# A change to a kernel

A Trainium2 kernel in Tile. Each change is traced through the code before it is run; then its result is given, and at the end why.

## The inputs

The reference program's inputs, by name, type and shape:

~~~text
L0_attn_x: float32 [4, 2048, 256]
L0_attn_qkv_w: float32 [256, 768]
L0_attn_qkv_b: float32 [768]
L0_attn_out_w: float32 [256, 256]
L0_attn_out_b: float32 [256]
L0_ffn_gate_w: float32 [16, 256]
L0_ffn_gate_bias: float32 [16]
L0_ffn_w1: float32 [16, 192, 256]
L0_ffn_w2: float32 [16, 256, 192]
L0_ffn_w3: float32 [16, 192, 256]
L0_ffn_ws1: float32 [192, 256]
L0_ffn_ws2: float32 [256, 192]
L0_ffn_ws3: float32 [192, 256]
L0_c: float32 [4, 256]
L0_wmod: float32 [256, 1536]
~~~

## The kernel

This version passes the check below.

~~~python
from contextlib import ExitStack
import concourse.bass as bass
import concourse.tile as tile
from concourse import mybir
from concourse.masks import make_causal_mask, make_identity
from concourse._compat import with_exitstack
F32 = mybir.dt.float32
FR = mybir.dt.float32r
BF = mybir.dt.bfloat16
U32 = mybir.dt.uint32
I32 = mybir.dt.int32
AF = mybir.ActivationFunctionType
ALU = mybir.AluOpType
AX = mybir.AxisListType
P = 128
B, T, D = 4, 2048, 256
H, HD = 16, 16
NG = 4
BT = 512
NQ = T // BT
NB = B * NQ
E, I = 16, 192
EW = 2 * 2 * I + 2 * D
N = B * T
TT = 512
REG = N + TT
NT = (4 * N + E * (TT - 1)) // TT
VG = 4 * (HD + 1) + 16
SCALE = HD**-0.5
EPS = 1e-5
NEG = -1e30
class Background:
    def __init__(self):
        self.queue = []
        self.bank = 0
        self.pulled = 0
    def add(self, gen):
        self.queue.append(gen)
        if len(self.queue) == 1:
            self.ready()
    def ready(self):
        if self.queue:
            self.bank = next(self.queue[0])
    def pull(self, n=1, banks=99):
        used = 0
        while n > 0 and self.queue and used + self.bank <= banks:
            used += self.bank
            n -= 1
            self.pulled += 1
            try:
                self.bank = next(self.queue[0])
            except StopIteration:
                self.queue.pop(0)
                self.bank = 0
                self.ready()
        return used
    def drain(self, to=0):
        while len(self.queue) > to:
            self.pull(1)
@with_exitstack
def adaln_attention_moe(
    ctx: ExitStack,
    tc: tile.TileContext,
    x: bass.AP,
    qkv_w: bass.AP,
    qkv_b: bass.AP,
    out_w: bass.AP,
    out_b: bass.AP,
    gate_w: bass.AP,
    gate_bias: bass.AP,
    w_all: bass.AP,
    c: bass.AP,
    wmod: bass.AP,
    rope: bass.AP,
    before: bass.AP,
    small: bass.AP,
    out: bass.AP,
):
    nc = tc.nc
    PSUM = bass.MemoryType.PSUM
    const = ctx.enter_context(tc.tile_pool(name="const", bufs=1))
    dram = ctx.enter_context(tc.tile_pool(name="dram", bufs=1, space=bass.MemoryType.DRAM))
    ident = const.tile([P, P], F32, name="ident")
    make_identity(nc, ident)
    mhalf = const.tile([P, 4], F32, name="mhalf")
    nc.vector.memset(mhalf, -0.5)
    cT = const.tile([P, 2, B], F32, name="cT")
    nc.sync.dma_start(cT, c)
    gwT = const.tile([P, 2, E], F32, name="gwT")
    nc.sync.dma_start(gwT, gate_w)
    gbias = const.tile([P, E], F32, name="gbias")
    nc.sync.dma_start(gbias, gate_bias.partition_broadcast(P))
    bef = const.tile([P, E, E], F32, name="bef")
    nc.sync.dma_start(bef, before.partition_broadcast(P))
    sml = const.tile([P, 3, E], F32, name="sml")
    nc.sync.dma_start(sml, small.partition_broadcast(P))
    befb = const.tile([P, E, E], BF, name="befb")
    nc.vector.tensor_copy(befb, bef)
    iota, first, steps = (sml[:, k, :] for k in range(3))
    iota_p = const.tile([P, 1], F32, name="iota_p")
    nc.gpsimd.iota(iota_p, [[0, 1]], base=0, channel_multiplier=1, allow_small_or_imprecise_dtypes=True)
    earlier = const.tile([P, P], BF, name="earlier")
    nc.gpsimd.memset(earlier, 1.0)
    nc.gpsimd.affine_select(
        out=earlier, in_=earlier, compare_op=ALU.is_gt, fill=0.0, base=0,
        pattern=[[1, P]], channel_multiplier=-1,
    )
    ones = const.tile([P, P], BF, name="ones")
    nc.vector.memset(ones, 1.0)
    xs = dram.tile([E * REG, D], F32, name="xs")
    yd = dram.tile([NT * TT, D], F32, name="yd")
    with tc.tile_pool(name="zero", bufs=1) as zp:
        zeros = zp.tile([P, TT // P * D], F32, name="zeros")
        nc.vector.memset(zeros, 0.0)
        for e in range(E):
            nc.scalar.dma_start(
                xs[e * REG : e * REG + TT, :].rearrange("(p t) d -> p (t d)", p=P), zeros
            )
    mod = const.tile([P, 4, B], F32, name="mod")
    def gate(pool, g, name):
        sign = pool.tile(list(g.shape), F32, name=f"sign{name}")
        nc.vector.tensor_scalar(sign, g, 0.0, 2.0, ALU.is_ge, ALU.mult)
        nc.vector.tensor_scalar_add(sign, sign, -1.0)
        mag = pool.tile(list(g.shape), F32, name=f"mag{name}")
        nc.vector.tensor_scalar_mul(mag, g, -1.0)
        nc.vector.tensor_max(mag, mag, g)
        nc.vector.tensor_scalar_max(mag, mag, 0.25)
        nc.vector.tensor_mul(g, sign, mag)
    with tc.tile_pool(name="modw", bufs=1) as mw, tc.tile_pool(
        name="modp", bufs=1, space=PSUM
    ) as mp:
        wm = mw.tile([P, 2, 6 * D], F32, name="wm")
        nc.sync.dma_start(wm, wmod.rearrange("(k p) n -> p k n", p=P))
        sg = mw.tile([P, 2, B], F32, name="sg")
        nc.scalar.activation(sg, cT, AF.Sigmoid)
        nc.vector.tensor_mul(sg, sg, cT)
        pm = mp.tile([P, 4, B], F32, name="pm")
        for m in range(4):
            for k in range(2):
                nc.tensor.matmul(
                    pm[:, m, :],
                    lhsT=wm[:, k, m * P : (m + 1) * P],
                    rhs=sg[:, k, :],
                    start=(k == 0),
                    stop=(k == 1),
                )
        nc.vector.tensor_copy(mod, pm)
        nc.vector.tensor_scalar_add(mod[:, 2:4, :], mod[:, 2:4, :], 1.0)
        rows = mw.tile([B, 4, D], F32, name="rows")
        for m in range(4):
            pr = mp.tile([B, D], F32, name=f"pr{m}")
            for k in range(2):
                nc.tensor.matmul(
                    pr,
                    lhsT=sg[:, k, :],
                    rhs=wm[:, k, (2 + m) * D : (3 + m) * D],
                    start=(k == 0),
                    stop=(k == 1),
                )
            nc.vector.tensor_copy(rows[:, m, :], pr)
        nc.vector.tensor_scalar_add(rows[:, 2, :], rows[:, 2, :], 1.0)
        gate(mw, rows[:, 0, :], "a")
        gate(mw, rows[:, 3, :], "b")
        rowd = dram.tile([B, 4 * D], F32, name="rowd")
        nc.sync.dma_start(rowd, rows.rearrange("b m d -> b (m d)"))
    x1d = [dram.tile([P, 4 * D], F32, name=f"x1d{n}") for n in range(NB)]
    hTd = [dram.tile([P, 2 * BT], F32, name=f"hTd{n}") for n in range(NB)]
    rowx = const.tile([P, NB, 4, 4], U32, name="rowx")
    wts = const.tile([P, NB, 4, 4], F32, name="wts")
    run = const.tile([P, E], F32, name="run")
    nc.vector.tensor_copy(run, first)
    between = const.tile([1, 1], F32, name="between")
    def normalise(xb, pools, xn=None):
        mv = pools.tile([P, 4, 2], F32, tag="mv", name="mv")
        for t in range(4):
            st = pools.tile([P, 6], F32, tag="bst", name="bst")
            nc.vector.bn_stats(st, xb[:, t, :])
            nc.vector.bn_aggr(mv[:, t, :], st)
        yield 0
        rs = pools.tile([P, 4], F32, tag="rs", name="rs")
        nc.vector.tensor_scalar_add(rs, mv[:, :, 1], EPS)
        nc.gpsimd.tensor_tensor(rs, rs, mhalf, ALU.pow)
        yield 0
        if xn is None:
            xn = pools.tile([P, 4, D], F32, tag="xn", name="xn", bufs=1)
        for t in range(4):
            nc.vector.tensor_scalar(
                xn[:, t, :], xb[:, t, :], mv[:, t, 0:1], rs[:, t : t + 1], ALU.subtract, ALU.mult
            )
        return xn
    def transposed(rows, to, pools, psum, tag, evict):
        hT = pools.tile([P, 2, BT], F32, tag=to, name=to, bufs=1)
        for k in range(2):
            if k:
                yield 1
            pt = psum.tile([P, BT], F32, tag=tag, name="pt")
            for t in range(4):
                nc.tensor.transpose(
                    pt[:, t * P : (t + 1) * P], rows[:, t, k * P : (k + 1) * P], ident
                )
            evict(hT[:, k, :], pt, k)
        return hT
    def route(lg, tp):
        sc = tp.tile([P, 4, E], F32, tag="sc", name="sc")
        nc.scalar.activation(sc, lg, AF.Exp, scale=-1.0)
        yield 0
        nc.vector.tensor_scalar_add(sc, sc, 1.0)
        nc.vector.reciprocal(sc, sc)
        sb = tp.tile([P, 4, E], F32, tag="sb", name="sb")
        nc.vector.tensor_add(sb, sc, gbias.unsqueeze(1).to_broadcast([P, 4, E]))
        sg = sb.rearrange("p t (g e) -> p (t g) e", e=4)
        prs = tp.tile([P, 16, 6], F32, tag="prs", name="prs", bufs=1)
        nc.vector.tensor_add(prs[:, :, 0:3], sg[:, :, 0:3], sg[:, :, 1:4])
        nc.vector.tensor_add(prs[:, :, 3:5], sg[:, :, 0:2], sg[:, :, 2:4])
        nc.vector.tensor_add(prs[:, :, 5:6], sg[:, :, 0:1], sg[:, :, 3:4])
        gs = tp.tile([P, 4, 4], F32, tag="gs", name="gs")
        nc.vector.tensor_reduce(gs.rearrange("p t g -> p (t g)"), prs, AX.X, ALU.max)
        yield 0
        def ranks(v, k, allowed):
            full = [P, 4, k, k]
            other = v.unsqueeze(2).to_broadcast(full)
            own = v.unsqueeze(3).to_broadcast(full)
            eng = nc.gpsimd if k == E else nc.vector
            gt = tp.tile(full, BF, tag=f"gt{k}", name=f"gt{k}", bufs=1)
            nc.vector.tensor_tensor(gt, other, own, ALU.is_gt)
            eq = tp.tile(full, BF, tag=f"eq{k}", name=f"eq{k}", bufs=1)
            nc.vector.tensor_tensor(eq, other, own, ALU.is_equal)
            if k == E:
                yield 0
            eng.tensor_tensor(
                eq, eq, befb[:, :k, :k].unsqueeze(1).to_broadcast(full), ALU.mult
            )
            if k == E:
                yield 0
            eng.tensor_tensor(gt, gt, eq, ALU.add)
            if k == E:
                yield 0
            if allowed is not None:
                eng.tensor_tensor(gt, gt, allowed.unsqueeze(2).to_broadcast(full), ALU.mult)
            if k == E:
                yield 0
                yield 0
            rk = tp.tile([P, 4, k], F32, tag=f"rk{k}", name=f"rk{k}")
            nc.vector.tensor_reduce(rk, gt, AX.X, ALU.add)
            return rk
        rg = yield from ranks(gs, 4, None)
        am = tp.tile([P, 4, E], BF, tag="am", name="am")
        nc.vector.tensor_scalar(
            am.rearrange("p t (g e) -> p (t g) e", e=4),
            rg.rearrange("p t g -> p (t g)").unsqueeze(2).to_broadcast([P, 16, 4]),
            2.0,
            None,
            ALU.is_lt,
        )
        yield 0
        re = yield from ranks(sb, E, am)
        yield 0
        ch = tp.tile([P, 4, E], F32, tag="ch", name="ch")
        nc.vector.scalar_tensor_tensor(ch, re, 4.0, am, ALU.is_lt, ALU.mult)
        w = tp.tile([P, 4, E], F32, tag="w", name="w")
        nc.vector.tensor_mul(w, ch, sc)
        den = tp.tile([P, 4], F32, tag="den", name="den")
        nc.vector.tensor_reduce(den, w, AX.X, ALU.add)
        nc.vector.tensor_scalar_add(den, den, 1e-20)
        nc.vector.reciprocal(den, den)
        nc.vector.tensor_mul(w, w, den.unsqueeze(2).to_broadcast([P, 4, E]))
        nc.vector.tensor_scalar_mul(w, w, 2.5)
        yield 0
        return re, ch, w
    modbs = [None]
    def send(n, xp, tp, psum, tag):
        yield 0
        xb = xp.tile([P, 4, D], F32, tag="xs", name="xb")
        nc.sync.dma_start(xb.rearrange("p t d -> p (t d)"), x1d[n])
        for _ in range(3):
            yield 0
        if n % NQ == 0:
            modb = tp.tile([P, 2, D], F32, tag="modb", name="modb", bufs=1)
            nc.sync.dma_start(
                modb.rearrange("p m d -> p (m d)"), rowd[n // NQ, D : 3 * D].partition_broadcast(P)
            )
            modbs[0] = modb
        h = yield from normalise(xb, tp, xb)
        yield 0
        for m, op in ((1, ALU.mult), (0, ALU.add)):
            for t in (slice(0, 2), slice(2, 4)):
                nc.gpsimd.tensor_tensor(
                    h[:, t], h[:, t], modbs[0][:, m, :].unsqueeze(1).to_broadcast([P, 2, D]), op
                )
                yield 0
        yield 1
        def evict(to, pt, k):
            nc.scalar.copy(to, pt)
        hT = yield from transposed(h, "hT2", tp, psum, tag, evict)
        nc.sync.dma_start(hTd[n], hT.rearrange("p k t -> p (k t)"))
        yield 0
        yield 1
        lg = psum.tile([P, 4, E], F32, tag=tag, name="lg")
        for t in range(4):
            for k in range(2):
                nc.tensor.matmul(
                    lg[:, t, :],
                    lhsT=hT[:, k, t * P : (t + 1) * P],
                    rhs=gwT[:, k, :],
                    start=(k == 0),
                    stop=(k == 1),
                )
        re, ch, w = yield from route(lg, tp)
        chb = tp.tile([P, 4, E], BF, tag="chb", name="chb")
        nc.vector.tensor_copy(chb, ch)
        yield 0
        yield 1
        pk = psum.tile([P, 2, 4, E], F32, tag=tag, name="pk")
        for k, m in enumerate((earlier, ones)):
            nc.tensor.matmul(
                pk[:, k].rearrange("p t e -> p (t e)"),
                lhsT=m,
                rhs=chb.rearrange("p t e -> p (t e)"),
                start=True,
                stop=True,
            )
        pos = tp.tile([P, 4, E], F32, tag="pos", name="pos")
        for t in range(4):
            nc.vector.tensor_add(pos[:, t, :], pk[:, 0, t, :], run)
            nc.vector.tensor_add(run, run, pk[:, 1, t, :])
        full = [P, 4, 4, E]
        sel = tp.tile(full, F32, tag="sel", name="sel", bufs=1)
        nc.vector.tensor_tensor(
            sel,
            re.unsqueeze(2).to_broadcast(full),
            iota[:, :4].unsqueeze(1).unsqueeze(3).to_broadcast(full),
            ALU.is_equal,
        )
        nc.vector.tensor_mul(sel, sel, ch.unsqueeze(2).to_broadcast(full))
        yield 0
        for of, to in ((pos, rowx), (w, wts)):
            each = tp.tile(full, F32, tag="each", name="each", bufs=1)
            nc.vector.tensor_mul(each, sel, of.unsqueeze(2).to_broadcast(full))
            got = tp.tile([P, 4, 4], F32, tag="got", name="got", bufs=1)
            nc.vector.tensor_reduce(got, each, AX.X, ALU.add)
            nc.vector.tensor_copy(to[:, n], got)
        yield 0
        for t in range(4):
            for j in range(4):
                s_ = nc.gpsimd.indirect_dma_start(
                    out=xs[:, :],
                    out_offset=bass.IndirectOffsetOnAxis(ap=rowx[:, n, t, j : j + 1], axis=0),
                    in_=h[:, t, :],
                    in_offset=None,
                )
                tc.declare_no_dep(s_.ins, group="rows", reason="rows are distinct")
                tc.add_to_no_dep_group("rows", s_.ins)
                nc.gpsimd.memset(between, 0.0)
                if (t, j) != (3, 3):
                    yield 0
    qd = [dram.tile([2 * NG * P, BT], F32, name=f"qd{n}") for n in range(NB)]
    kd = [dram.tile([2 * NG * P, BT], F32, name=f"kd{n}") for n in range(NB)]
    vd = [dram.tile([P, NG, 4, VG], F32, name=f"vd{n}") for n in range(NB)]
    with ExitStack() as actx:
        acst = actx.enter_context(tc.tile_pool(name="acst", bufs=1))
        kvp = actx.enter_context(tc.tile_pool(name="kv", bufs=3))
        xp = actx.enter_context(tc.tile_pool(name="xa", bufs=1))
        tp = actx.enter_context(tc.tile_pool(name="ta", bufs=2))
        ep = actx.enter_context(tc.tile_pool(name="ea", bufs=5))
        psp = actx.enter_context(tc.tile_pool(name="ps", bufs=3, space=PSUM))
        pop = actx.enter_context(tc.tile_pool(name="po", bufs=1, space=PSUM))
        wps = actx.enter_context(tc.tile_pool(name="wps", bufs=1, space=PSUM))
        EN = mybir.EngineType
        actx.enter_context(tc.manual_schedule(engines={EN.PE, EN.Activation, EN.DVE, EN.Pool}))
        idb = acst.tile([P, P], BF, name="idb")
        nc.vector.tensor_copy(idb, ident)
        mask = acst.tile([P, 4, P], BF, name="mask")
        make_causal_mask(nc, mask[:, 0, :], NEG)
        for t in range(1, 4):
            nc.vector.tensor_copy(mask[:, t, :], mask[:, 0, :])
        pick = acst.tile([P, P], FR, name="pick")
        nc.vector.memset(pick.bitcast(F32), 0.0)
        for j in range(4):
            nc.vector.memset(pick[32 * j : 32 * j + 2, :].bitcast(F32), 1.0)
        wqkv = acst.tile([P, 2, 3 * D], F32, name="wqkv")
        nc.sync.dma_start(wqkv, qkv_w.rearrange("(k p) n -> p k n", p=P))
        bqkv = acst.tile([P, 3 * D], F32, name="bqkv")
        nc.sync.dma_start(bqkv, qkv_b.partition_broadcast(P))
        wo = acst.tile([P, 2, D], F32, name="wo")
        nc.sync.dma_start(wo, out_w)
        ob = acst.tile([P, D], F32, name="ob")
        nc.sync.dma_start(ob, out_b.partition_broadcast(P))
        rp = acst.tile([P, T // P, 2, 2, HD // 2], F32, name="rp")
        nc.sync.dma_start(rp, rope)
        mparts, mbs = [], []
        for n in range(2):
            t_ = acst.tile([P, 4, 4, 2 + NQ], F32, name=f"mparts{n}")
            nc.gpsimd.memset(t_, NEG)
            mparts.append(t_)
            t_ = acst.tile([P, 4, P], FR, name=f"mb{n}")
            nc.gpsimd.memset(t_.bitcast(F32), 0.0)
            mbs.append(t_)
        va_new = acst.tile([P, NG, 4, VG], F32, name="va")
        vh = va_new[:, :, :, : 4 * (HD + 1)].rearrange("p g t (h e) -> p g t h e", e=HD + 1)
        nc.gpsimd.memset(va_new, 0.0)
        for g in range(NG):
            nc.gpsimd.memset(vh[:, g, :, :, 0:1], 1.0)
        def prologue(n):
            b, qb = divmod(n, NQ)
            yield 0
            xb = xp.tile([P, 4, D], F32, tag="xp", name="xb")
            nc.sync.dma_start(xb, x[n * BT : (n + 1) * BT, :].rearrange("(t p) d -> p t d", p=P))
            for _ in range(3):
                yield 0
            xn = yield from normalise(xb, tp)
            yield 1
            def evict(to, pt, k):
                nc.scalar.activation(
                    to,
                    pt,
                    AF.Identity,
                    bias=mod[:, k, b : b + 1],
                    scale=mod[:, 2 + k, b : b + 1],
                )
            hT = yield from transposed(xn, "hT", tp, wps, "w", evict)
            high = tp.tile([P, 4, BT], FR, tag="high", name="high", bufs=1)
            low = tp.tile([P, 4, BT], FR, tag="low", name="low", bufs=1)
            rest = None
            def lower(cols, whole):
                nc.gpsimd.tensor_tensor(
                    low[:, :, cols], whole, high[:, :, cols].bitcast(F32), ALU.subtract
                )
            for t in range(4):
                lT = [hT[:, k, t * P : (t + 1) * P] for k in range(2)]
                yield 1
                pq = wps.tile([P, BT], F32, tag="w", name="pq")
                for k in range(2):
                    nc.tensor.matmul(
                        pq, lhsT=lT[k], rhs=wqkv[:, k, : 2 * D], start=(k == 0), stop=(k == 1)
                    )
                qk = tp.tile([P, 2 * D], F32, tag="qk", name="qk", bufs=1)
                nc.vector.tensor_add(qk, pq, bqkv[:, : 2 * D])
                yield 0
                if rest is not None:
                    lower(*rest)
                yield 1
                pv = wps.tile([P, D], F32, tag="w", name="pv")
                for k in range(2):
                    nc.tensor.matmul(
                        pv, lhsT=lT[k], rhs=wqkv[:, k, 2 * D :], start=(k == 0), stop=(k == 1)
                    )
                nc.vector.tensor_add(
                    vh[:, :, t, :, 1:],
                    pv.rearrange("p (g h e) -> p g h e", g=NG, e=HD),
                    bqkv[:, 2 * D :].rearrange("p (g h e) -> p g h e", g=NG, e=HD),
                )
                parts = qk.rearrange("p (h e two) -> p h e two", e=HD // 2, two=2)
                full = [P, 2 * H, 2, HD // 2]
                prod = []
                for s in range(2):
                    yield 0
                    r_ = tp.tile(full, F32, tag=f"r{s}", name=f"r{s}", bufs=1)
                    nc.gpsimd.tensor_tensor(
                        r_,
                        parts[:, :, :, s].unsqueeze(2).to_broadcast(full),
                        rp[:, qb * 4 + t, s].unsqueeze(1).to_broadcast(full),
                        ALU.mult,
                    )
                    prod.append(r_.rearrange("p h a e -> p h (a e)"))
                xr = prod[0]
                yield 0
                nc.gpsimd.tensor_tensor(xr, xr, prod[1], ALU.add)
                yield 0
                yield 1
                pt = wps.tile([P, 4, P], F32, tag="w", name="ptq")
                for c_ in range(4):
                    nc.tensor.transpose(
                        pt[:, c_, :],
                        xr[:, 8 * c_ : 8 * c_ + 8, :].rearrange("p h d -> p (h d)"),
                        ident,
                    )
                cols = slice(t * P, (t + 1) * P)
                nc.scalar.copy(high[:, :, cols], pt)
                whole = tp.tile([P, 4, P], F32, tag="whole", name="whole", bufs=1)
                nc.scalar.copy(whole, pt)
                rest = (cols, whole)
            yield 0
            lower(*rest)
            for c_ in range(4):
                yield 0
                to = (qd, kd)[c_ // 2][n].rearrange("(h part d) t -> part h d t", part=4, d=HD)
                to = to[:, 8 * (c_ % 2) : 8 * (c_ % 2) + 8]
                for part in range(4):
                    of = (high, low, *((high, low) if c_ < 2 else (low, high)))[part]
                    nc.sync.dma_start(to[part], of[:, c_, :].bitcast(F32))
            nc.sync.dma_start(vd[n], va_new)
        qts, kts, vas = {}, {}, {}
        def pairs(rows, g):
            return rows[2 * g * P : (2 * g + 2) * P, :].rearrange("(q p) t -> p q t", p=P)
        def load(i):
            n, g = divmod(i, NG)
            b, qb = divmod(n, NQ)
            qt = kvp.tile([P, 2, BT], FR, tag="qt", name="qt")
            nc.sync.dma_start(qt.bitcast(F32), pairs(qd[n], g))
            kt = kvp.tile([P, 2, T], FR, tag="kt", name="kt")
            va = kvp.tile([P, T // P, VG], F32, tag="vg", name="vg")
            for kb in range(qb + 1):
                m = b * NQ + kb
                nc.sync.dma_start(
                    kt[:, :, kb * BT : (kb + 1) * BT].bitcast(F32), pairs(kd[m], g)
                )
                nc.sync.dma_start(va[:, 4 * kb : 4 * kb + 4, :], vd[m][:, g])
            qts[i], kts[i], vas[i] = qt, kt, va
        mts = {}
        def row_max(i):
            n, g = divmod(i, NG)
            qb = n % NQ
            qt, kt = qts[i], kts[i]
            parts = mparts[i % 2]
            for q in range(2):
                def scores(ps, t, key, width, to, stop=True):
                    for half in range(2):
                        rows = slice(64 * half, 64 * half + 64)
                        nc.tensor.matmul(
                            ps[:, half, to : to + width],
                            lhsT=qt[rows, q, t * P : (t + 1) * P],
                            rhs=kt[rows, q, key : key + width],
                            start=True,
                            stop=stop,
                            skip_group_check=True,
                        )
                def best(ps, to, width):
                    nc.vector.tensor_reduce(to, ps[:, :, :width], AX.X, ALU.max)
                mine = parts[:, 2 * q : 2 * q + 2]
                for kb in range(qb):
                    for t in range(4):
                        yield 0
                        ps = psp.tile([P, 2, BT], F32, tag="s", name="ps")
                        scores(ps, t, kb * BT, BT, 0)
                        best(ps, mine[:, :, t, 2 + kb], BT)
                yield 0
                ps = psp.tile([P, 2, BT], F32, tag="s", name="ps")
                for t in range(4):
                    scores(ps, t, qb * BT + t * P, P, t * P, stop=False)
                for half in range(2):
                    nc.tensor.matmul(
                        ps[:, half, :],
                        lhsT=idb,
                        rhs=mask.rearrange("p t k -> p (t k)"),
                        start=False,
                        stop=True,
                        skip_group_check=True,
                    )
                nc.vector.tensor_reduce(
                    mine[:, :, :, 0],
                    ps.rearrange("p h (t k) -> p h t k", k=P),
                    AX.X,
                    ALU.max,
                )
                for t in range(1, 4):
                    yield 0
                    ps = psp.tile([P, 2, BT], F32, tag="s", name="ps")
                    scores(ps, t, qb * BT, t * P, 0)
                    best(ps, mine[:, :, t, 1], t * P)
            yield 0
            negm = tp.tile([P, 2, 2, 4], F32, tag="negm", name="negm")
            nc.vector.tensor_reduce(
                negm.rearrange("p q h t -> p (q h) t"),
                parts[:, :, :, : 2 + qb],
                AX.X,
                ALU.max,
                negate=True,
            )
            mb = mbs[i % 2].rearrange("p t (h q e) -> p q h t e", h=2, q=2)
            for q in range(2):
                nc.vector.tensor_copy(mb[:, q, :, :, 0], negm[:, q])
                nc.vector.tensor_sub(mb[:, q, :, :, 1], negm[:, q], mb[:, q, :, :, 0].bitcast(F32))
            yield 1
            pm = wps.tile([P, BT], F32, tag="w", name="pmx")
            for t in range(4):
                nc.tensor.transpose(
                    pm[:, t * P : (t + 1) * P], mbs[i % 2][:, t, :].bitcast(F32), ident
                )
            mt = tp.tile([P, BT], FR, tag="mt", name="mt")
            nc.scalar.copy(mt, pm)
            mts[i] = mt
        def max_pieces(i):
            return 8 * (i // NG % NQ + 1)
        atoks = {}
        def divided(i, osb):
            n, g = divmod(i, NG)
            yield 1
            if g == 0:
                while n and n - 1 not in turned:
                    ends.pull(1)
                atoks[n] = tp.tile([P, 4, D], F32, tag="atok", name="atok", bufs=1)
            pt = wps.tile([P, 4, P], F32, tag="w", name="pot")
            for t in range(4):
                nc.tensor.transpose(pt[:, t, :], osb[:, t * P : (t + 1) * P], ident)
            each = pt.rearrange("p t (j e) -> p t j e", e=32)
            rl = tp.tile([P, 4, 4], F32, tag="rl", name="rl")
            nc.vector.reciprocal(rl, each[:, :, :, 0])
            nc.vector.tensor_tensor(
                atoks[n][:, :, 64 * g : 64 * g + 64].rearrange("p t (j e) -> p t j e", e=HD),
                each[:, :, :, 1 : HD + 1],
                rl.unsqueeze(3).to_broadcast([P, 4, 4, HD]),
                ALU.mult,
            )
            if g == NG - 1:
                ends.add(finish(n))
        turned, gates = set(), {}
        def finish(n):
            b = n // NQ
            yield 0
            if n % NQ == 0:
                garow = tp.tile([P, 2 * H, 2, HD // 2], F32, tag="r1", name="garow", bufs=1)
                garow = garow.rearrange("p h a e -> p (h a e)")[:, :D]
                nc.sync.dma_start(garow, rowd[b, :D].partition_broadcast(P))
                wog = tp.tile([P, 2, D], F32, tag="wog", name="wog", bufs=1)
                nc.gpsimd.tensor_tensor(
                    wog, wo, garow.unsqueeze(1).to_broadcast([P, 2, D]), ALU.mult
                )
                obg = tp.tile([P, D], F32, tag="obg", name="obg", bufs=1)
                nc.gpsimd.tensor_tensor(obg, ob, garow, ALU.mult)
                gates[0] = (wog, obg)
            wog, obg = gates[0]
            xb = xp.tile([P, 4, D], F32, tag="xf", name="xb")
            nc.sync.dma_start(xb, x[n * BT : (n + 1) * BT, :].rearrange("(t p) d -> p t d", p=P))
            yield 1
            def evict(to, pt, k):
                nc.scalar.copy(to, pt)
            aT = yield from transposed(atoks.pop(n), "aT", tp, wps, "w", evict)
            turned.add(n)
            halves = (slice(0, 2), slice(2, 4))
            for t in halves:
                yield 0
                nc.gpsimd.tensor_tensor(
                    xb[:, t], xb[:, t], obg.unsqueeze(1).to_broadcast([P, 2, D]), ALU.add
                )
            for t2 in range(2):
                yield 1
                ps = wps.tile([P, 2, D], F32, tag="w", name="pj")
                for t in range(2):
                    at = (2 * t2 + t) * P
                    for k in range(2):
                        nc.tensor.matmul(
                            ps[:, t, :],
                            lhsT=aT[:, k, at : at + P],
                            rhs=wog[:, k, :],
                            start=(k == 0),
                            stop=(k == 1),
                        )
                nc.vector.tensor_add(xb[:, halves[t2]], xb[:, halves[t2]], ps)
            nc.sync.dma_start(x1d[n], xb.rearrange("p t d -> p (t d)"))
            after.add(send(n, xp, tp, wps, "w"))
        ahead, maxes, over = Background(), Background(), Background()
        ends, after = Background(), Background()
        ahead.add(prologue(0))
        ahead.drain()
        PIECES = ahead.pulled
        ahead.pulled = 0
        load(0)
        load(1)
        maxes.add(row_max(0))
        maxes.drain()
        for n in range(1, NB):
            ahead.add(prologue(n))
        marks = [(0, 0), (8, 1), (30, 2), (70, 3), (126, 4.7), (160, 6), (320, 10), (480, 14), (540, 15)]
        def due(at):
            for (a0, v0), (a1, v1) in zip(marks, marks[1:]):
                if at <= a1:
                    return int(-(-PIECES * (v0 + (v1 - v0) * (at - a0) / (a1 - a0)) // 1))
            return PIECES * marks[-1][1]
        def weigh(step):
            i, k_, nkt, off, es, va, po = step
            if po is None:
                po = pop.tile([P, BT], F32, tag="po", name="po")
            for j in range(4):
                nc.tensor.matmul(
                    po[32 * j : 32 * j + 32, off:],
                    lhsT=va[:, k_, j * (HD + 1) : j * (HD + 1) + 32],
                    rhs=es[j // 2][:, j % 2, off:],
                    start=(k_ == 0),
                    stop=(k_ == nkt - 1),
                )
            if k_ == nkt - 1:
                osb = tp.tile([P, BT], F32, tag="osb", name="osb", bufs=1)
                nc.scalar.copy(osb, po)
                over.add(divided(i, osb))
            return po
        at = owed = 0
        for i in range(NB * NG):
            n, g = divmod(i, NG)
            b, qb = divmod(n, NQ)
            nkt = 4 * (qb + 1)
            if i + 2 < NB * NG:
                m = (i + 2) // NG
                ahead.pull(m * PIECES - ahead.pulled)
                load(i + 2)
            offs = [max(0, k_ - 4 * qb) * P for k_ in range(nkt)]
            share = [2.0 - off / BT for off in offs[: nkt - 2]]
            left = max_pieces(i + 1) if i + 1 < NB * NG else 0
            if left:
                maxes.add(row_max(i + 1))
            drawn = 0
            def draw(upto):
                nonlocal drawn
                want = min(left, -(-left * upto // sum(share)))
                maxes.pull(int(want - drawn))
                drawn = max(drawn, int(want))
            qt, kt, va, mt = qts.pop(i), kts.pop(i), vas.pop(i), mts.pop(i)
            po = held = None
            for k_, off in enumerate(offs):
                width = BT - off
                es = [ep.tile([P, 2, BT], F32, tag="e", name="e") for q in range(2)]
                sts = [psp.tile([P, 2, BT], F32, tag="s", name="st") for q in range(2)]
                for q in range(2):
                    for h_ in range(2):
                        rows = slice(64 * h_ + 32 * q, 64 * h_ + 32 * q + 32)
                        nc.tensor.matmul(
                            sts[q][:, h_, off:], lhsT=pick[rows, :], rhs=mt[rows, off:],
                            start=True, stop=False,
                        )
                for q in range(2):
                    for h_ in range(2):
                        rows = slice(64 * h_, 64 * h_ + 64)
                        nc.tensor.matmul(
                            sts[q][:, h_, off:],
                            lhsT=kt[rows, q, k_ * P : (k_ + 1) * P],
                            rhs=qt[rows, q, off:],
                            start=False,
                            stop=True,
                        )
                for q in range(2):
                    nc.scalar.activation(
                        es[q][:, :, off:], sts[q][:, :, off:], AF.Exp, scale=SCALE
                    )
                    if k_ >= 4 * qb:
                        nc.gpsimd.affine_select(
                            out=es[q][:, :, off : off + P],
                            in_=es[q][:, :, off : off + P],
                            compare_op=ALU.is_ge,
                            fill=0.0,
                            base=0,
                            pattern=[[0, 2], [1, P]],
                            channel_multiplier=-1,
                        )
                draw(sum(share[:k_]) + (share[k_] / 2 if k_ < nkt - 2 else 0))
                if held is not None:
                    po = weigh(held)
                draw(sum(share[: k_ + 1]))
                held = (i, k_, nkt, off, es, va, po)
                at += 1
                if k_ == nkt - 2:
                    maxes.pull(1)
                if k_ == nkt - 1:
                    maxes.drain()
                    weigh(held)
                    continue
                banks = 1
                banks -= over.pull(1, banks)
                banks -= ends.pull(2, banks)
                behind = due(at) - ahead.pulled
                banks -= ahead.pull(behind, banks + (behind > 4))
                owed = min(owed + 1.4, 4) if after.queue else 0
                had = after.pulled
                after.pull(int(owed), max(banks, 0))
                owed -= after.pulled - had
        for rest in (over, ends, after):
            rest.drain()
    wp = ctx.enter_context(tc.tile_pool(name="wexp", bufs=3))
    xp = ctx.enter_context(tc.tile_pool(name="xm", bufs=3))
    tp = ctx.enter_context(tc.tile_pool(name="tm", bufs=2))
    hp = ctx.enter_context(tc.tile_pool(name="hm", bufs=3))
    gup = ctx.enter_context(tc.tile_pool(name="gu", bufs=4, space=PSUM))
    yps = ctx.enter_context(tc.tile_pool(name="yps", bufs=1, space=PSUM))
    tps = ctx.enter_context(tc.tile_pool(name="tps", bufs=1, space=PSUM))
    def small_tile(name, shape):
        return tp.tile(shape, F32, name=name, bufs=1)
    nrow = small_tile("nrow", [P, E])
    nc.vector.tensor_sub(nrow, run, first)
    more = small_tile("more", [P, E, E])
    nc.vector.tensor_tensor(
        more,
        nrow.unsqueeze(2).to_broadcast([P, E, E]),
        steps.unsqueeze(1).to_broadcast([P, E, E]),
        ALU.is_gt,
    )
    ntile = small_tile("ntile", [P, E])
    nc.vector.tensor_reduce(ntile, more, AX.X, ALU.add)
    nc.vector.tensor_mul(more, bef, ntile.unsqueeze(1).to_broadcast([P, E, E]))
    upto = small_tile("upto", [P, E])
    nc.vector.tensor_reduce(upto, more, AX.X, ALU.add)
    nc.vector.tensor_add(upto, upto, ntile)
    shift = small_tile("shift", [P, E])
    nc.vector.scalar_tensor_tensor(shift, upto, float(TT), run, ALU.mult, ALU.subtract)
    leap = small_tile("leap", [P, E])
    nc.vector.tensor_sub(leap[:, 1:], shift[:, 1:], shift[:, : E - 1])
    at = small_tile("at", [P, 1])
    nc.vector.tensor_scalar_add(at, upto[:, E - 1 : E], -1.0)
    nc.vector.tensor_tensor(at, at, iota_p, ALU.min)
    past = small_tile("past", [P, E])
    nc.vector.tensor_scalar(past, upto, at, None, ALU.is_le)
    tab = small_tile("tab", [P, 2])
    nc.vector.tensor_reduce(tab[:, 0:1], past, AX.X, ALU.add)
    mine = small_tile("mine", [P, E])
    nc.vector.tensor_scalar(mine, iota, tab[:, 0:1], None, ALU.is_equal)
    into = small_tile("into", [P, E])
    nc.vector.tensor_scalar(into, shift, -1.0, None, ALU.mult)
    nc.vector.tensor_mul(into, into, mine)
    nc.vector.tensor_reduce(tab[:, 1:2], into, AX.X, ALU.add)
    nc.vector.scalar_tensor_tensor(tab[:, 1:2], at, float(TT), tab[:, 1:2], ALU.mult, ALU.add)
    tabi = tp.tile([P, 2], I32, name="tabi", bufs=1)
    nc.vector.tensor_copy(tabi, tab)
    tabd = dram.tile([P, 2], I32, name="tabd")
    nc.sync.dma_start(tabd, tabi)
    table = tp.tile([1, 2 * P], I32, name="table", bufs=1)
    nc.sync.dma_start(table, tabd.rearrange("p c -> (p c)").unsqueeze(0))
    wts_, xts, xTs = {}, {}, {}
    issued = []
    def entry(i, k, high):
        with ExitStack() as s_:
            if issued:
                s_.enter_context(tc.issue_after(issued[-1].ins))
            return nc.sync.value_load(
                table[0:1, 2 * i + k : 2 * i + k + 1], min_val=0, max_val=high
            )
    def load(i):
        e = entry(i, 0, E - 1)
        wt = wp.tile([P, EW], F32, tag="wt", name="wt")
        nc.sync.dma_start(wt, w_all[bass.ds(e, 1), :, :].rearrange("o p n -> (o p) n"))
        r = entry(i, 1, E * REG - TT)
        xt = xp.tile([P, TT // P, D], F32, tag="xt", name="xt")
        d_ = nc.sync.dma_start(
            xt.rearrange("p t d -> p (t d)"),
            xs[bass.ds(r, TT), :].rearrange("(p t) d -> p (t d)", p=P),
        )
        issued.append(d_)
        wts_[i], xts[i] = wt, xt
    def turn(i):
        xt = xts.pop(i)
        xT = tp.tile([P, 2, TT], F32, tag="xT", name="xT")
        for k in range(2):
            pt = tps.tile([P, TT], F32, tag=f"t{k}", name="ptx")
            for t in range(TT // P):
                nc.tensor.transpose(
                    pt[:, t * P : (t + 1) * P], xt[:, t, k * P : (k + 1) * P], ident
                )
            if k:
                nc.vector.tensor_copy(xT[:, k, :], pt)
            else:
                nc.scalar.copy(xT[:, k, :], pt)
        xTs[i] = xT
    def gate_up(wt, xT, cols):
        ps = gup.tile([P, TT], F32, tag="gu", name="gu")
        for k in range(2):
            nc.tensor.matmul(
                ps,
                lhsT=wt[:, k * 2 * I + cols : k * 2 * I + cols + P],
                rhs=xT[:, k, :],
                start=(k == 0),
                stop=(k == 1),
            )
        return ps
    def silu_mul(to, g, u):
        nc.scalar.activation(to, g, AF.Sigmoid)
        nc.vector.tensor_mul(to, to, g)
        nc.vector.tensor_mul(to, to, u)
    def inner_a(wt, xT):
        g, u = gate_up(wt, xT, 0), gate_up(wt, xT, P)
        ha = hp.tile([P, TT], F32, tag="ha", name="ha")
        silu_mul(ha, g, u)
        return ha
    def inner_b(wt, xT):
        gu = gate_up(wt, xT, 2 * P)
        hb = hp.tile([64, TT], F32, tag="hb", name="hb")
        silu_mul(hb, gu[:64, :], gu[64:, :])
        return hb
    def outer(wt, ha, hb, t2):
        ps = yps.tile([P, 2, D], F32, tag=f"y{t2}", name=f"y{t2}")
        for t in range(2):
            at_ = (2 * t2 + t) * P
            nc.tensor.matmul(
                ps[:, t, :],
                lhsT=ha[:, at_ : at_ + P],
                rhs=wt[:, 4 * I : 4 * I + D],
                start=True,
                stop=False,
            )
            nc.tensor.matmul(
                ps[:, t, :],
                lhsT=hb[:, at_ : at_ + P],
                rhs=wt[:64, 4 * I + D : 4 * I + 2 * D],
                start=False,
                stop=True,
            )
        return ps
    def give(i, ha, hb):
        yt = hp.tile([P, TT // P, D], F32, tag="yt", name="yt")
        for t2 in range(2):
            ps = outer(wts_[i], ha, hb, t2)
            if t2:
                nc.vector.tensor_copy(yt[:, 2:, :], ps)
            else:
                nc.scalar.copy(yt[:, :2, :], ps)
        nc.sync.dma_start(
            yd[i * TT : (i + 1) * TT, :].rearrange("(p t) d -> p (t d)", p=P),
            yt.rearrange("p t d -> p (t d)"),
        )
    load(0)
    load(1)
    turn(0)
    held = None
    for i in range(NT + 1):
        if i < NT:
            ha = inner_a(wts_[i], xTs[i])
        if held is not None:
            give(*held)
            wts_.pop(i - 1)
        if i < NT:
            if i + 2 < NT:
                load(i + 2)
            hb = inner_b(wts_[i], xTs.pop(i))
            if i + 1 < NT:
                turn(i + 1)
            held = (i, ha, hb)
    rowf = tp.tile([P, NB * 16], F32, name="rowf", bufs=1)
    nc.vector.tensor_copy(rowf, rowx.rearrange("p n t j -> p (n t j)"))
    there = tp.tile([P, NB * 16], F32, name="there", bufs=1)
    nc.vector.tensor_scalar(there, rowf, shift[:, 0:1], None, ALU.add)
    for e in range(1, E):
        step = tp.tile([P, NB * 16], F32, tag="step", name="step")
        nc.vector.tensor_scalar(step, rowf, float(e * REG), leap[:, e : e + 1], ALU.is_ge, ALU.mult)
        nc.vector.tensor_add(there, there, step)
    rowy = tp.tile([P, NB, 4, 4], U32, name="rowy", bufs=1)
    nc.vector.tensor_copy(rowy.rearrange("p n t j -> p (n t j)"), there)
    wsh = wp.tile([P, EW], F32, tag="wt", name="wsh")
    nc.sync.dma_start(wsh, w_all[E])
    for n in range(NB):
        if n % NQ == 0:
            gb = tp.tile([P, D], F32, tag="gb", name="gb")
            nc.sync.dma_start(gb, rowd[n // NQ, 3 * D :].partition_broadcast(P))
        hT = xp.tile([P, 2, BT], F32, tag="hTs", name="hTs")
        nc.sync.dma_start(hT.rearrange("p k t -> p (k t)"), hTd[n])
        xb = xp.tile([P, 4, D], F32, tag="xb", name="xm")
        nc.sync.dma_start(xb.rearrange("p t d -> p (t d)"), x1d[n])
        yg = xp.tile([P, 4, 4, D], F32, tag="yg", name="yg", bufs=2)
        for t in range(4):
            for j in range(4):
                nc.gpsimd.indirect_dma_start(
                    out=yg[:, t, j, :],
                    out_offset=None,
                    in_=yd[:, :],
                    in_offset=bass.IndirectOffsetOnAxis(ap=rowy[:, n, t, j : j + 1], axis=0),
                )
        ha, hb = inner_a(wsh, hT), inner_b(wsh, hT)
        acc = tp.tile([P, 4, D], F32, tag="acc", name="acc")
        for t2 in range(2):
            ps = outer(wsh, ha, hb, t2)
            for t in (2 * t2, 2 * t2 + 1):
                for j in range(4):
                    nc.vector.scalar_tensor_tensor(
                        acc[:, t, :],
                        yg[:, t, j, :],
                        wts[:, n, t, j : j + 1],
                        acc[:, t, :] if j else ps[:, t % 2, :],
                        ALU.mult,
                        ALU.add,
                    )
        nc.vector.tensor_mul(acc, acc, gb.unsqueeze(1).to_broadcast([P, 4, D]))
        nc.vector.tensor_add(acc, acc, xb)
        nc.sync.dma_start(out[n * BT : (n + 1) * BT, :].rearrange("(t p) d -> p t d", p=P), acc)
def _rope():
    import numpy as np
    inv = np.float32(1.0) / np.float32(10000.0) ** (
        np.arange(0, HD, 2, dtype=np.float32) / np.float32(HD)
    )
    freqs = np.arange(T, dtype=np.float32)[:, None] * inv[None, :]
    both = np.concatenate([np.sin(freqs), np.cos(freqs)], axis=-1)
    sin, cos = both[:, ::2], both[:, 1::2]
    tab = np.stack([np.stack([cos, sin], 1), np.stack([-sin, cos], 1)], 1)
    return np.ascontiguousarray(tab.reshape(T // P, P, 2, 2, HD // 2).transpose(1, 0, 2, 3, 4))
def kernel(**inputs):
    import numpy as np
    import concourse.bacc as bacc
    from concourse.bass_utils import run_bass_kernel_spmd
    v = {k[3:]: np.asarray(a) for k, a in inputs.items()}
    def rows_on_partitions(a):
        return a.reshape(-1, P, a.shape[-1]).transpose(1, 0, 2)
    def packed(w1, w3, w2):
        w1, w3 = rows_on_partitions(w1.T), rows_on_partitions(w3.T)
        w2 = np.concatenate([w2.T, np.zeros((64, D), np.float32)])
        up = np.concatenate([w1[..., :P], w3[..., :P], w1[..., P:], w3[..., P:]], axis=2)
        return np.concatenate(
            [up.reshape(P, -1), rows_on_partitions(w2).reshape(P, -1)], axis=1
        )
    experts = [packed(*(v[f"ffn_w{i}"][e] for i in (1, 3, 2))) for e in range(E)]
    experts.append(packed(*(v[f"ffn_ws{i}"] for i in (1, 3, 2))))
    before = np.tril(np.ones((E, E), np.float32), -1)
    n_ = np.arange(E, dtype=np.float32)
    small = np.stack([n_, n_ * REG + TT, n_ * TT])
    arrays = {
        "x": v["attn_x"].reshape(B * T, D),
        "qkv_w": v["attn_qkv_w"],
        "qkv_b": v["attn_qkv_b"],
        "out_w": rows_on_partitions(v["attn_out_w"]),
        "out_b": v["attn_out_b"],
        "gate_w": rows_on_partitions(v["ffn_gate_w"].T),
        "gate_bias": v["ffn_gate_bias"],
        "w_all": np.stack(experts),
        "c": rows_on_partitions(v["c"].T),
        "wmod": v["wmod"],
        "rope": _rope(),
        "before": before,
        "small": small,
    }
    arrays = {f"in_{k}": np.ascontiguousarray(a) for k, a in arrays.items()}
    nc = bacc.Bacc("TRN2", target_bir_lowering=False, num_devices=1)
    args = [
        nc.dram_tensor(k, a.shape, mybir.dt.from_np(a.dtype), kind="ExternalInput").ap()
        for k, a in arrays.items()
    ]
    args.append(nc.dram_tensor("out", (B * T, D), F32, kind="ExternalOutput").ap())
    with tile.TileContext(nc) as tc:
        adaln_attention_moe(tc, *args)
    r = run_bass_kernel_spmd(nc, [arrays], core_ids=[0])
    return r.results[0]["out"].reshape(B, T, D)
~~~

## The check

Each version is built for the chip and then run in the instruction-level simulator with its race detector on. The run must end, and the outputs must be finite and agree with the reference within bounds. A version can fail by a data race, a semaphore race, a deadlock, NaN or inf, wrong values, a read of memory that it has not written, or a refusal by the build. The simulator fills memory that was never written with NaN and refuses most reads of bytes that still belong to an earlier tile. Tile gives a tile its slot at its first write; tiles of one tag take their slots in the order in which the code first writes them, while other ready work may be reordered; a deadlock over slots is found when the kernel is built.

## Change 1, to the kernel above

~~~diff
--- before.py
+++ after.py
@@ -513,14 +513,14 @@
             qt, kt = qts[i], kts[i]
             parts = mparts[i % 2]
             for q in range(2):
-                def scores(ps, t, key, width, to, stop=True):
+                def scores(ps, t, key, width, to, start=True, stop=True):
                     for half in range(2):
                         rows = slice(64 * half, 64 * half + 64)
                         nc.tensor.matmul(
                             ps[:, half, to : to + width],
                             lhsT=qt[rows, q, t * P : (t + 1) * P],
                             rhs=kt[rows, q, key : key + width],
-                            start=True,
+                            start=start,
                             stop=stop,
                             skip_group_check=True,
                         )
@@ -535,17 +535,19 @@
                         best(ps, mine[:, :, t, 2 + kb], BT)
                 yield 0
                 ps = psp.tile([P, 2, BT], F32, tag="s", name="ps")
+                for k in range(2):
+                    for half in range(2):
+                        rows = slice(64 * (half ^ k), 64 * (half ^ k) + 64)
+                        nc.tensor.matmul(
+                            ps[:, half, :],
+                            lhsT=idb[rows, :],
+                            rhs=mask[rows].rearrange("p t k -> p (t k)"),
+                            start=(k == 0),
+                            stop=False,
+                            skip_group_check=True,
+                        )
                 for t in range(4):
-                    scores(ps, t, qb * BT + t * P, P, t * P, stop=False)
-                for half in range(2):
-                    nc.tensor.matmul(
-                        ps[:, half, :],
-                        lhsT=idb,
-                        rhs=mask.rearrange("p t k -> p (t k)"),
-                        start=False,
-                        stop=True,
-                        skip_group_check=True,
-                    )
+                    scores(ps, t, qb * BT + t * P, P, t * P, start=False, stop=(t == 3))
                 nc.vector.tensor_reduce(
                     mine[:, :, :, 0],
                     ps.rearrange("p h (t k) -> p h t k", k=P),
@@ -868,36 +870,41 @@
         return ha
     def inner_b(wt, xT):
         gu = gate_up(wt, xT, 2 * P)
-        hb = hp.tile([64, TT], F32, tag="hb", name="hb")
-        silu_mul(hb, gu[:64, :], gu[64:, :])
+        hb = hp.tile([P, TT // 2], F32, tag="hb", name="hb")
+        for half in range(2):
+            cols = slice(half * TT // 2, (half + 1) * TT // 2)
+            silu_mul(hb[64 * half : 64 * half + 64, :], gu[:64, cols], gu[64:, cols])
         return hb
-    def outer(wt, ha, hb, t2):
-        ps = yps.tile([P, 2, D], F32, tag=f"y{t2}", name=f"y{t2}")
+    def outer(wt, ha, hb):
+        pss = [yps.tile([P, 2, D], F32, tag=f"y{half}", name=f"y{half}") for half in range(2)]
+        for half in range(2):
+            for t in range(2):
+                at_ = (2 * half + t) * P
+                nc.tensor.matmul(
+                    pss[half][:, t, :],
+                    lhsT=ha[:, at_ : at_ + P],
+                    rhs=wt[:, 4 * I : 4 * I + D],
+                    start=(t == 0),
+                    stop=False,
+                    skip_group_check=True,
+                )
         for t in range(2):
-            at_ = (2 * t2 + t) * P
-            nc.tensor.matmul(
-                ps[:, t, :],
-                lhsT=ha[:, at_ : at_ + P],
-                rhs=wt[:, 4 * I : 4 * I + D],
-                start=True,
-                stop=False,
-            )
-            nc.tensor.matmul(
-                ps[:, t, :],
-                lhsT=hb[:, at_ : at_ + P],
-                rhs=wt[:64, 4 * I + D : 4 * I + 2 * D],
-                start=False,
-                stop=True,
-            )
-        return ps
+            for half in range(2):
+                rows = slice(64 * half, 64 * half + 64)
+                nc.tensor.matmul(
+                    pss[half][:, t, :],
+                    lhsT=hb[rows, t * P : (t + 1) * P],
+                    rhs=wt[rows, 4 * I + D : 4 * I + 2 * D],
+                    start=False,
+                    stop=(t == 1),
+                    skip_group_check=True,
+                )
+        return pss
     def give(i, ha, hb):
         yt = hp.tile([P, TT // P, D], F32, tag="yt", name="yt")
-        for t2 in range(2):
-            ps = outer(wts_[i], ha, hb, t2)
-            if t2:
-                nc.vector.tensor_copy(yt[:, 2:, :], ps)
-            else:
-                nc.scalar.copy(yt[:, :2, :], ps)
+        pss = outer(wts_[i], ha, hb)
+        nc.scalar.copy(yt[:, :2, :], pss[0])
+        nc.vector.tensor_copy(yt[:, 2:, :], pss[1])
         nc.sync.dma_start(
             yd[i * TT : (i + 1) * TT, :].rearrange("(p t) d -> p (t d)", p=P),
             yt.rearrange("p t d -> p (t d)"),
@@ -950,8 +957,9 @@
                 )
         ha, hb = inner_a(wsh, hT), inner_b(wsh, hT)
         acc = tp.tile([P, 4, D], F32, tag="acc", name="acc")
+        pss = outer(wsh, ha, hb)
         for t2 in range(2):
-            ps = outer(wsh, ha, hb, t2)
+            ps = pss[t2]
             for t in (2 * t2, 2 * t2 + 1):
                 for j in range(4):
                     nc.vector.scalar_tensor_tensor(
@@ -984,7 +992,7 @@
         return a.reshape(-1, P, a.shape[-1]).transpose(1, 0, 2)
     def packed(w1, w3, w2):
         w1, w3 = rows_on_partitions(w1.T), rows_on_partitions(w3.T)
-        w2 = np.concatenate([w2.T, np.zeros((64, D), np.float32)])
+        w2 = np.concatenate([w2.T, w2.T[P:]])
         up = np.concatenate([w1[..., :P], w3[..., :P], w1[..., P:], w3[..., P:]], axis=2)
         return np.concatenate(
             [up.reshape(P, -1), rows_on_partitions(w2).reshape(P, -1)], axis=1
~~~

### Trace

1. The hunks in order, without judgement.
   - `scores` gains a `start` argument. It writes `ps` (tag `s`, two PSUM banks, one per `half`).
   - In the diagonal block of `row_max`, two K=128 mask matmuls after the scores become four K=64 mask matmuls before them, with rows `64 * (half ^ k)`. The scores then run with `start=False`.
   - `inner_b`: `hb` goes from `[64, 512]` to `[128, 256]` (tag `hb`), filled by two `silu_mul` calls.
   - `outer` now makes both `y0` and `y1` (one bank each) and returns a list. Its hb matmuls use rows 0-63 and 64-127.
   - `give` and the final loop take `pss`.
   - Host `packed`: the 64 zero rows become a copy of `w2.T[P:]`.

2. Values of the mask block. Does the split mask still sum to the whole mask? For half 0, k=0 uses `idb[0:64, :]` with `mask[0:64]`. That gives the mask on output partitions 0-63 and zero on 64-127. Then k=1 uses rows 64-127 and adds the other part. Half 1 takes the two parts in the opposite order. Both sums are the full mask, and -1e30 is finite in bf16 and fp32. The operands are both bf16 with equal partition starts, 0 or 64, so they are legal row tiles.

3. Written bits in that block. `start=(k == 0)` comes once per bank and covers all 512 columns: it clears the bank's bits, overwrites and sets them. The k=1 matmul then accumulates. The four score slices, at columns 0, 128, 256 and 384 with `start=False`, accumulate onto set bits. Could a later start erase them? None occurs before `tensor_reduce`. The other callers, `scores(ps, t, kb * BT, BT, 0)` and `scores(ps, t, qb * BT, t * P, 0)`, keep `start=True` by default. Positional arguments end at `to`, so inserting `start` before `stop` shifts nothing.

   In the old order, each score start cleared the bank's earlier bits, so the mask could overwrite the first three slices. The maximum is only a stabiliser for softmax, which makes both forms usable. The new values are the proper masked maxima.

4. PE order in that block, with banks called b0 (half 0) and b1 (half 1), and row tiles r0 (rows 0-63) and r64:
   - M1: k=0, half=0, r0 to b0.
   - M2: k=0, half=1, r64 to b1.
   - M3: k=1, half=0, r64 to b0.
   - M4: k=1, half=1, r0 to b1.
   - S0: r0 to b0, then r64 to b1, and so on for t=1 to 3.

   M1 and M3 write the same bank and all four quadrants from disjoint row tiles. M2 and M4 do the same on b1. M3 and S0's first matmul are another such pair on b0.

5. Does anything order M1 and M3? Both are TensorE instructions on one PSUM tile. Tile gives such a pair queue order only and adds no semaphore, and it leaves the row-tile case to the kernel. The Trainium skill's PSUM page says different row tiles may not access one PSUM bank at the same time, that software must synchronise them, and that two such writes of one tiling mode into one bank and quadrant raise a collision.

   Does M2 close it? M2 and M3 share r64, so M3 follows M2 on those rows. M1 and M2 lie on different rows and run together. M1 starts first with the same N=512, and the TensorE page states that matmuls start and end in program order, so M1 ends no later than M2. However, back-to-back matmuls on the same rows pipeline: the next fill overlaps the last drain. M3 may therefore begin while M2 drains, and M1 drains at about the same time. Completion in order does not mean M1 has ended before M3 starts. The `half ^ k` swap narrows the overlap but does not remove it.

6. Does the earlier code contain the same pattern? The old mask had K=128, covering both row tiles, so it shared rows with each score matmul. In the main loop, `pick[rows, :]` uses rows `64 * h_ + 32 * q`, and the later `kt` matmul into that bank uses rows `64 * h_` to `64 * h_ + 63`, which contain them. Those pairs share rows in the array. The disjoint pair M1/M3 is new, and no K=128 instruction stands between them.

7. First and last trips. For i=0 (qb=0) there are no full key blocks, so the diagonal block is the first score work, and it runs in `maxes.drain()` for i=0. It runs twice, for q=0 and q=1. A middle trip with qb=2 first does 8 full-block pieces per q, each with one row tile per bank, and then meets the same M1-M4. The last i, 63, has the same four. Exposure therefore begins in the first `row_max`.

8. `inner_b`. For half 1, `hb[64:128]` is written from `gu[:64, 256:512]`, then multiplied by that and by `gu[64:, 256:512]`. Each VectorE instruction has one SBUF and one PSUM input, so it respects the one-PSUM-input limit and the rule on two SBUF inputs does not apply. All 128 by 256 elements are written before use. The tile shrinks from 2 KiB to 1 KiB per partition.

9. `outer`. Token column `(2 * half + t) * P` sits at `hb[64 * half.., t * P]`, as `inner_b` wrote it. The `ha` matmul with t=0 clears the bank, and t=1 finds clear bits and overwrites. Could t=1 be issued first, having disjoint columns? Same-bank TensorE pairs keep queue order.

   The hb matmuls send r0 only to `y0` and r64 only to `y1`. Each follows K=128 matmuls that share its rows. No disjoint pair meets in one bank here.

10. Weights and readers. `w2.T` has 192 rows; with `w2.T[128:192]` appended it has 256. Block 1 then holds the last 64 rows on both partition halves, which matches `wt[rows, ...]`. The width EW is unchanged. `give` and the final loop read `pss[0]` for tokens 0-255 and `pss[1]` for the rest. Both `y` tags have one slot, and their readers release them before the next `outer`.

11. Weighing. The values, bits, shapes and host packing hold. What remains open is M1 against M3 (with M2/M4, M3/S0 and M4/S0): writes from disjoint row tiles into one bank with only queue order between them. The program-order end of matmuls makes a real overlap narrow, so a timing-based check could let it through. A check that asks for an ordering finds none. The forecast is a PSUM bank conflict in the first `row_max`.

Verdict before the run: it fails with a data race (chance of passing: 39 in 100).

### Result

The version failed with a data race.

~~~text
PsumBankConflict: PSUM bank conflict (core 0): PE WRITE(ps_481) and the earlier PE WRITE(ps_481) both use PSUM bank 0, partitions 0-31, and nothing orders them: the earlier instruction is PE instruction #58 and engine PE is only synchronized with PE instructions through #52. PSUM collision: two Tensor Engine matmuls from different row tiles (stationary operands at SBUF partitions 0 and 64, tiling mode 64x128) write the same PSUM bank quadrant (partitions 0-127 and 0-127) without ordering. The PE array runs different row tiles of one tiling mode concurrently; on trn2 this is NRT error 1004 (PSUM_COLLISION) at 4 or more fp32 columns per matmul and silently wrong sums at 1-2 columns.
Prior Instruction I-482 :  PE Matmult out=[dt.float32@ps_481_set:[[1024, 128], [1, 512]]] in=[dt.bfloat16@mask_284_set:[[512, 64], [1, 512]], dt.bfloat16@idb_282_set:[[128, 64], [1, 128]]] start_tensor_calc=True stop_tensor_calc=False tile_size=(64, 128) tile_position=(0, 0) ldweights=False 
Current Instruction I-484 :  PE Matmult out=[dt.float32@ps_481_set:[[1024, 128], [1, 512]]] in=[dt.bfloat16@mask_284_set+32768:[[512, 64], [1, 512]], dt.bfloat16@idb_282_set+8192:[[128, 64], [1, 128]]] start_tensor_calc=False stop_tensor_calc=False tile_size=(64, 128) tile_position=(64, 0) ldweights=False 
~~~

## Trying a fix

Steps 4 and 5 found it. Instructions I-482 and I-484 are M1 and M3: `idb[rows, :]` at partitions 0 and 64, both into bank 0 of `ps_481`. `64 * (half ^ k)` sends both row tiles to each bank; one K=128 mask matmul per bank removes every such pair.

~~~diff
--- before.py
+++ after.py
@@ -536,15 +536,13 @@
                 yield 0
                 ps = psp.tile([P, 2, BT], F32, tag="s", name="ps")
-                for k in range(2):
-                    for half in range(2):
-                        rows = slice(64 * (half ^ k), 64 * (half ^ k) + 64)
-                        nc.tensor.matmul(
-                            ps[:, half, :],
-                            lhsT=idb[rows, :],
-                            rhs=mask[rows].rearrange("p t k -> p (t k)"),
-                            start=(k == 0),
-                            stop=False,
-                            skip_group_check=True,
-                        )
+                for half in range(2):
+                    nc.tensor.matmul(
+                        ps[:, half, :],
+                        lhsT=idb,
+                        rhs=mask.rearrange("p t k -> p (t k)"),
+                        start=True,
+                        stop=False,
+                        skip_group_check=True,
+                    )
                 for t in range(4):
                     scores(ps, t, qb * BT + t * P, P, t * P, start=False, stop=(t == 3))
~~~

Each bank now gets one mask matmul over all 128 rows, then scores from a single 64-row tile that shares rows with it. The start covers all 512 columns, so the scores still add to the full mask. No tile grows. The remaining risk is what the first error hid: the true masked maxima in softmax, and the 64-row `hb` matmuls in `outer`, where `y0` and `y1` each meet only one row tile after the K=128 ones. Both look sound. Chance of passing: 88 in 100.

The patched version passed the check.

The run confirms that the split mask was the fault and that the rest of the change passes with it removed; the patched version was not run on a chip. The patch cures the fault without adding a wait. It gives up the two 64-row mask tiles per bank and keeps the mask ahead of the scores. The hunks in `inner_b`, `outer` and `packed` passed only together. No further place to mend shows.

## Why change 1 failed

The deciding rule comes from the Trainium skill's PSUM page: different row tiles of one tiling mode may not write one PSUM bank and quadrant at the same time, and software must order them. Tile adds only queue order. Before the change, each bank's scores came from one 64-row tile, and the mask matmul after them used all 128 rows.

A chip is exposed too: the page measured error 1004 for such writes at 4 or more columns. Whether this exact staggered order overlaps on silicon was not run.

The trace in hindsight. Step 5 decided it, with the order that step 4 listed. The result settles its doubt whether M2 closes the pair: for the check it does not. Step 4's "M3 and S0's first matmul are another such pair on b0" is true of the row tiles, but the message does not report that pair. The tracing of the row tiles in `outer` (step 9) and of the shared rows in the main loop (step 6) agrees with the patched version, which keeps those lines and passes.

To carry over. When a full-height matmul is split into 64-row matmuls, list for each PSUM bank the row tiles that write it in succession: two disjoint row tiles of one tiling mode that write the same quadrant of one bank need an ordering, and swapping the order between banks does not supply it.
